# A change to a kernel

A Trainium2 kernel in Tile for eight cores. Each change is traced through the code before it is run; then its result is given, and at the end why.

## The inputs

From the reference program:

~~~python
kernel_name = 'mk_adj_ffn_d1_adj_r2_58df77'
~~~

The reference program's inputs, by name, type and shape, before any split over the cores:

~~~text
x: bfloat16 [3327, 256]
adj: bfloat16 [3327, 3327]
L0_gnn_W: bfloat16 [4, 64, 64]
L0_gnn_V: bfloat16 [4, 2, 64, 1]
L0_gnn_enc_bn_gamma: bfloat16 [256]
L0_gnn_enc_bn_beta: bfloat16 [256]
L0_gnn_enc_mlp_W: bfloat16 [256, 256]
L0_gnn_enc_mlp_b: bfloat16 [256]
L0_gnn_enc_mlp_bn_gamma: bfloat16 [256]
L0_gnn_enc_mlp_bn_beta: bfloat16 [256]
L0_gnn_dec_mlp_W: bfloat16 [256, 256]
L0_gnn_dec_mlp_b: bfloat16 [256]
L0_gnn_dec_mlp_bn_gamma: bfloat16 [256]
L0_gnn_dec_mlp_bn_beta: bfloat16 [256]
L0_ffn_Wg: bfloat16 [256, 8]
L0_ffn_bg: bfloat16 [8]
L0_ffn_W1: bfloat16 [8, 256, 1024]
L0_ffn_b1: bfloat16 [8, 1024]
L0_ffn_W2: bfloat16 [8, 1024, 256]
L0_ffn_b2: bfloat16 [8, 256]
~~~

## The kernel

This version passes the check below. Parts that the changes do not touch are left out, as marked.

~~~python
import concourse.bass as bass
import concourse.tile as tile
from concourse import mybir
dt = mybir.dt
ALU = mybir.AluOpType
AF = mybir.ActivationFunctionType
BF, F32 = dt.bfloat16, dt.float32
N, F, H = 3327, 256, 4
NT = 26
L = 416
# ... lines 11 to 16 stand in the diff
def kernel(tc, ins, outs):
    nc = tc.nc
    V, S, G, T = nc.vector, nc.scalar, nc.gpsimd, nc.tensor
    out = outs[0]
    pid = nc.partition_id()
    i0 = pid * 384
    c0 = nc.s_assert_within(3072 + 32 * pid - (pid // 4), 3072, 3295,
                            skip_runtime_bounds_check_because="pid is in range(8)")
    x, adj = ins["x"], ins["adj"]
    from contextlib import ExitStack
    es = ExitStack()
    with es:
        es.enter_context(nc.allow_low_precision(reason="bf16 intermediates"))
        cst = es.enter_context(tc.sbuf_pool(name="cst", bufs=1))
        sm = es.enter_context(tc.sbuf_pool(name="sm", bufs=1))
        big = es.enter_context(tc.sbuf_pool(name="big", bufs=1))
        W1 = big.tile([128, E, 2, FF], BF, name="W1")
# ... lines 34 to 36 left out
        W2a = big.tile([128, 4, 8, F], BF, name="W2a")
# ... lines 38 to 42 left out
        xl = cst.tile([128, 4, F], BF, name="xl")
        nc.sync.dma_start(out=xl[:, 0:3, :], in_=x[bass.ds(i0, 384), :].rearrange("(k p) f -> p k f", p=128))
        nc.sync.dma_start(out=xl[0:32, 3, :], in_=x[bass.ds(c0, 32), :])
        def load_adj(a, b):
            nc.sync.dma_start_transpose(out=P[:, a:b, 0, 0:384], in_=adj[bass.ds(i0, 384), a * 128:b * 128])
            nc.sync.dma_start_transpose(out=P[:, a:b, 0, 384:416], in_=adj[bass.ds(c0, 32), a * 128:b * 128])
# ... lines 49 to 52 left out
        for r in range(2):
            nc.scalar.dma_start(out=Vr[64 * r:64 * r + 64], in_=Vv[r].unsqueeze(0).to_broadcast([64, 2, 2, 64]))
        names = ["enc_bn_gamma", "enc_bn_beta", "enc_mlp_b", "enc_mlp_bn_gamma", "enc_mlp_bn_beta",
                 "dec_mlp_b", "dec_mlp_bn_gamma", "dec_mlp_bn_beta"]
        rows = p0p.tile([128, 128], BF, name="rows")
        We = p0p.tile([128, 2, F], BF, name="We")
        Wd = p0p.tile([128, 2, F], BF, name="Wd")
        Wg = cst.tile([128, 2, E], BF, name="Wg")
        bgb = cst.tile([128, E], BF, name="bgb")
        b2 = cst.tile([E, F], BF, name="b2")
        ident = cst.tile([128, 128], BF, name="ident")
        inv256 = p0p.tile([128, 128], BF, name="inv256")
        Wf = p00p.tile([128, 2, 8], F32, name="Wf")
        Wbd = p0p.tile([128, 2, 128], BF, name="Wbd")
        zero = p0p.tile([128, 128], BF, name="zero")
# ... lines 68 to 73 stand in the diff
        mvl = sm.tile([128, 4, 2], F32, name="mvl")
        warm = sm.tile([128, 4], F32, name="warm")
        warmb = cst.tile([128, L], BF, name="warmb")
        V.memset(warmb[:], 0.0)
        def rsqrt(dst, src_var, eps):
            V.tensor_scalar(dst, src_var, eps, None, ALU.add)
            G.tensor_tensor(dst, dst, mhalf[:, 0:dst.shape[1]], op=ALU.pow)
        with tc.psum_pool(name="acc", bufs=1) as accp:
            acc = [accp.tile([128, 512], F32, name=f"acc{c}") for c in range(2)]
            sums = accp.tile([128, 4, H], F32, name="sums")
            gram = accp.tile([128, 512], F32, name="gram")
            ps = tc.psum_pool(name="ps", bufs=2)
            psp = ps.__enter__()
            order = tc.manual_schedule(engines={nc.tensor.engine, nc.vector.engine, nc.scalar.engine})
            order.__enter__()
            G.memset(ident[:], 0.0)
            G.affine_select(out=ident[:], in_=ident[:], compare_op=ALU.not_equal, fill=1.0,
                            base=0, pattern=[[-1, 128]], channel_multiplier=1)
            G.memset(Wbd[:], 0.0)
# ... lines 93 to 96 left out
            G.memset(i256[:], 1.0 / 256)
            G.memset(mhalf[:], -0.5)
            G.memset(ones1[:], 1.0)
            V.memset(flags[:], 1.0)
            V.memset(flags[:, 4:5], 0.0)
            V.memset(rows[:], 0.0)
            V.memset(warm[:], 0.0)
            for c in range(2):
                for r in range(2):
                    q = slice(64 * r, 64 * r + 64)
                    G.tensor_copy(Wbd[q, c, r * 64:r * 64 + 64], Wn[q, c, :])
            prod = p00p.tile([128, 2, 2, 64], F32, name="prod")
            wvf = p00p.tile([128, 2, 2], F32, name="wvf")
            for w in range(2):
                V.tensor_tensor(prod[:, :, w, :], Wn[:], Vr[:, :, w, :], op=ALU.mult)
            V.reduce_sum(wvf[:], prod[:], axis=mybir.AxisListType.X)
            for r in range(2):
                for c in range(2):
                    q = slice(64 * r, 64 * r + 64)
# ... lines 116 to 118 left out
            xlT = cst.tile([128, 2, L], BF, name="xlT")
            tpl = [psp.tile([128, 512], BF, name=f"tpl{c}", tag="a") for c in range(2)]
            for c in range(2):
                for k, (l0, n) in enumerate(ITS):
                    T.transpose(tpl[c][:, l0:l0 + n], xl[:n, k, c * 128:(c + 1) * 128], ident[:n, :n])
                S.copy(xlT[:, c, :], tpl[c][:, 0:L])
# ... lines 125 to 127 left out
            for k, (l0, n) in enumerate(ITS):
                V.bn_stats(stl[:n, k, :], xl[:n, k, :])
            for k, (l0, n) in enumerate(ITS):
                V.bn_aggr(mvl[:n, k, :], stl[:n, k, :])
            rsl = sm.tile([128, 4], F32, name="rsl")
            tml = sm.tile([128, 4], F32, name="tml")
            V.tensor_scalar(tml[:], mvl[:, :, 1], 1e-5, None, ALU.add)
# ... lines 135 to 137 left out
            V.tensor_tensor(Wf[:], Wf[:], mwf[:].unsqueeze(1).to_broadcast([128, 2, 8]), op=ALU.subtract)
            V.tensor_copy(Wfc[:, 0], Wf[:])
            V.tensor_tensor(Wfc[:, 1], Wf[:], Wfc[:, 0], op=ALU.subtract)
            V.reciprocal(rsl[:], tml[:])
            fps = psp.tile([128, 4, 8], F32, name="fps", tag="b")
            for k, (l0, n) in enumerate(ITS):
                for i in range(4):
                    T.matmul(fps[:n, k, :], lhsT=xlT[:, i // 2, l0:l0 + n], rhs=Wfc[:, i % 2, i // 2, :],
                             start=(i == 0), stop=(i == 3))
            mw = psp.tile([128, F], F32, name="mw", tag="b")
            for c in range(2):
                T.matmul(mw[:, c * 128:c * 128 + 128], lhsT=inv256[:], rhs=Wbd[:, c, :], start=True, stop=True)
            fl = sm.tile([128, 2, 4, H], F32, name="fl")
# ... lines 151 to 157 left out
            with tc.collective(replica_groups=GROUPS, shared_outs=[F2[:, 0:24, :], F2c[:]], sems=1) as cc:
                (r1,) = cc.sems
                i1 = cc.remote_dma_broadcast_einops(F2[:, 0:24, :], fl[:, 1, 0:3, :], remote_sem=r1, repeat="R p k f -> S p (R k) f")
                i1 += cc.remote_dma_broadcast_einops(F2c[:], fl[0:32, 1, 3, :], remote_sem=r1, repeat="R p f -> S p R f")
                cc.wait_inc(r1, i1, acquire=[F2[:, 0:24, :], F2c[:]])
# ... lines 163 to 187 left out
            def emit_xw(k):
                l0, n = ITS[k]
# ... lines 190 to 237 left out
            with tc.collective(replica_groups=GROUPS, shared_outs=[XA[c][:, 0:24, :] for c in range(2)] +
                               [XwC[c][:] for c in range(2)], sems=1) as cc:
                (r2,) = cc.sems
                i2 = 0
                for c in range(2):
                    i2 += cc.remote_dma_broadcast_einops(XA[c][:, 0:24, :], XwL[:, c, 0:3, :], remote_sem=r2, repeat="R p k f -> S p (R k) f")
                    i2 += cc.remote_dma_broadcast_einops(XwC[c][:], XwL[0:32, c, 3, :], remote_sem=r2, repeat="R p f -> S p R f")
                cc.wait_inc(r2, i2, acquire=[XA[c][:, 0:24, :] for c in range(2)] + [XwC[c][:] for c in range(2)])
# ... lines 246 to 258 left out
            prm = cst.tile([128, 128], F32, name="prm")
# ... lines 260 to 264 left out
            Wgc = cst.tile([128, 2, 2, E], BF, name="Wgc")
# ... lines 266 to 269 left out
            eps5 = cst.tile([128, 1], F32, name="eps5")
            eps6 = cst.tile([128, 1], F32, name="eps6")
            G.memset(eps5[:], 1e-5)
            G.memset(eps6[:], 1e-6)
            def par(n, c):
                i = 2 * names.index(n) + c
                return prm[:, i:i + 1]
            def par2(n):
                i = 2 * names.index(n)
                return prm[:, i:i + 2]
            def prep0():
                V.tensor_copy(cnt[:], flags[:, bass.ds(pid, 1)])
                tp2 = psp.tile([128, 128], BF, name="tp2", tag="a")
                T.transpose(tp2[:], rows[:], ident[:])
                V.tensor_copy(prm[:], tp2[:])
                V.tensor_scalar(nb[:, 2:4], par2("dec_mlp_b"), -1.0, None, ALU.mult)
            def prep1():
                tp = psp.tile([128, 256], BF, name="tp", tag="a")
                for c in range(2):
                    T.transpose(tp[:, c * 128:(c + 1) * 128], Wbd[:, c, :], ident[:])
                V.tensor_copy(WbdT[:].rearrange("p a b -> p (a b)"), tp[:, 0:256])
            def prep2(src, dst):
                tp3 = psp.tile([128, 2, F], BF, name="tp3", tag="a")
                for a in range(2):
                    for c in range(2):
                        T.transpose(tp3[:, c, a * 128:(a + 1) * 128], src[:, a, c * 128:(c + 1) * 128], ident[:])
                V.tensor_copy(dst[:], tp3[:])
            def prep3():
                be1b = sm.tile([128, 2], BF, name="be1b")
# ... lines 299 to 304 left out
                V.tensor_tensor(benc[:], zb[:], par2("enc_mlp_b"), op=ALU.add)
                V.tensor_scalar(nb[:, 0:2], benc[:], -1.0, None, ALU.mult)
                V.tensor_scalar(cen[:], nb[:, 0:2], 0.0, None, ALU.max)
                V.tensor_scalar(zs[:], benc[:], 0.0, None, ALU.min)
                S.activation(zs[:], zs[:], AF.Exp)
            def prep4():
                V.tensor_tensor(cen[:], cen[:], zs[:], op=ALU.add)
                be2b = sm.tile([128, 2], BF, name="be2b")
                V.tensor_copy(be2b[:], par2("enc_mlp_bn_beta"))
                by = psp.tile([128, 2], F32, name="by", tag="a")
# ... lines 315 to 317 left out
            def prep5():
                mg = psp.tile([128, E], F32, name="mg", tag="a")
                for c in range(2):
                    T.matmul(mg[:], lhsT=inv256[:], rhs=Wg[:, c, :], start=(c == 0), stop=(c == 1))
                V.tensor_tensor(Wgb[:], Wg[:], mg[:].unsqueeze(1).to_broadcast([128, 2, E]), op=ALU.subtract)
                V.tensor_copy(Wgc[:, 0], Wgb[:])
                V.tensor_tensor(Wgc[:, 1], Wgb[:], Wgc[:, 0], op=ALU.subtract)
            ds, checked = {}, []
            def emit_check(t):
                d = chkp.tile([128, L], BF, name="d", bufs=4)
                V.tensor_scalar(d[:], P[:, t, 0, :], 0.0, 1.0, ALU.is_equal, ALU.subtract)
                G.tensor_tensor(d[:], d[:], P[:, t, 0, :], op=ALU.add)
                ds[t] = d
                checked.append(t)
            def emit_gram(t):
                d = ds.pop(t)
                for k, (l0, n) in enumerate(ITS):
                    T.matmul(gram[:n, l0:l0 + n], lhsT=d[:, l0:l0 + n], rhs=d[:, l0:l0 + n], start=False, stop=(t == NT - 1),
                             skip_group_check=True)
            def emit_flag():
                bad = chkp.tile([128, L], BF, name="bad")
                nbad = chkp.tile([128, 1], F32, name="nbad")
                nbadb = chkp.tile([128, 1], BF, name="nbadb")
                V.tensor_scalar(bad[:], gram[:, 0:L], 0.0, 0.0, ALU.not_equal, ALU.add, accum_out=nbad[:])
                V.tensor_copy(nbadb[:], nbad[:])
                fp = psp.tile([1, 1], F32, name="fp", tag="a")
                T.matmul(fp[:], lhsT=nbadb[:], rhs=ones1[:], start=True, stop=True)
                V.tensor_scalar(flag_i[:], fp[:], 0.0, None, ALU.not_equal)
            T.matmul(gram[:, 0:128], lhsT=zero[:], rhs=zero[:], start=True, stop=False, skip_group_check=True)
# ... lines 347 to 352 stand in the diff
            for t in range(NT):
                if 8 <= t < 24:
                    e = (t - 8) // 2
                    if t % 2 == 0:
                        G.tensor_copy(W1[0:1, e, 0, 0:1], P[0:1, t - 1, 0, 0:1])
                        nc.sync.dma_start(out=W1[:, e], in_=ins["L0_ffn_W1"][e].rearrange("(c p) f -> p c f", p=128))
                    elif e < 4:
                        G.tensor_copy(W2a[0:1, e, 0, 0:1], P[0:1, t - 1, 0, 0:1])
                        nc.sync.dma_start(out=W2a[:, e], in_=ins["L0_ffn_W2"][e].rearrange("(m p) f -> p m f", p=128))
                if t == 0:
                    emit_check(0)
                emit_mask(t)
                for _ in range(2 if t in (7, 10, 13, 16) else 1):
# ... lines 366 to 373 left out
                for tt in sorted(ds):
# ... lines 375 to 377 left out
                if t == 24:
                    flag = nc.values_load(flag_i[0:1, 0:1], min_val=0, max_val=1)
# ... lines 380 to 382 left out
            with tc.If(flag):
                with tc.sbuf_pool(name="slow", bufs=1) as sp:
# ... lines 385 to 387 left out
                    def at(tile, t):
                        return tile[:, t] if isinstance(t, int) else tile[:, bass.ds(t, 1)].squeeze(1)
                    def adj_t(t):
                        last = isinstance(t, int)
                        cols = slice(3199, 3327) if last else bass.ds(t * 128, 128)
                        nat = sp.tile([128, 4, 128], BF, name="nat")
                        nc.sync.dma_start(out=nat[:, 0:3, :], in_=adj[bass.ds(i0, 384), cols].rearrange("(k p) f -> p k f", p=128))
                        nc.sync.dma_start(out=nat[0:32, 3, :], in_=adj[bass.ds(c0, 32), cols])
                        tpa = psp.tile([128, 512], BF, name="tpa", tag="a")
                        for k, (l0, n) in enumerate(ITS):
                            T.transpose(tpa[:, l0:l0 + n], nat[:n, k, :], ident[:n, :n])
# ... lines 399 to 401 left out
                        if last:
                            V.memset(aT[0:1, :], 0.0)
                        V.tensor_scalar(pen[:], aT[:], 0.0, -3e38, ALU.is_equal, ALU.mult)
                        return aT, pen
                    def scores(t, c, aT, pen):
                        u = sp.tile([128, 2, L], F32, name="u")
                        V.tensor_tensor(u[:], F1b[:, 2 * c:2 * c + 2], at(F2, t)[:, 2 * c:2 * c + 2].unsqueeze(2).to_broadcast([128, 2, L]), op=ALU.add)
                        S.activation(u[:], u[:], AF.Tanh, scale=0.5)
                        V.tensor_scalar(u[:], u[:], 0.5, 0.5, ALU.mult, ALU.add)
                        V.tensor_tensor(u[:], u[:], aT[:].unsqueeze(1).to_broadcast([128, 2, L]), op=ALU.mult)
                        V.tensor_tensor(u[:], u[:], pen[:].unsqueeze(1).to_broadcast([128, 2, L]), op=ALU.add)
# ... lines 413 to 418 left out
                    def attend1(t):
# ... lines 420 to 423 left out
                        for c in range(2):
                            u = scores(t, c, aT, pen)
                            V.tensor_tensor(u[:], u[:], mx[:, 2 * c:2 * c + 2], op=ALU.subtract)
                            S.activation(u[:], u[:], AF.Exp)
# ... lines 428 to 432 left out
                            for r in range(2):
                                T.matmul(acc[c][64 * r:64 * r + 64, 0:L], lhsT=xa[:, 64 * r:64 * r + 64], rhs=Pt[:, r, :], start=False, stop=done,
                                         skip_group_check=True)
                                for k, (l0, n) in enumerate(ITS):
                                    T.matmul(sums[:n, k, 2 * c + r:2 * c + r + 1], lhsT=Pt[:, r, l0:l0 + n], rhs=ones1[:], start=False, stop=done,
                                             skip_group_check=True)
# ... lines 439 to 452 left out
                    T.matmul(sums[:].rearrange("p a b -> p (a b)"), lhsT=zero[:], rhs=zero[:, 0:16], start=True, stop=False,
                             skip_group_check=True)
                    for c in range(2):
                        for q in range(4):
                            T.matmul(acc[c][:, q * 128:q * 128 + 128], lhsT=zero[:], rhs=zero[:], start=(q == 0), stop=False,
                                     skip_group_check=True)
# ... lines 459 to 485 left out
        ps2 = es.enter_context(tc.psum_pool(name="ps2", bufs=1))
        order = tc.manual_schedule(engines={nc.tensor.engine, nc.vector.engine, nc.scalar.engine})
        order.__enter__()
        def keep_warm(n, tag):
            junk = ps2.tile([128, 512], F32, name="junk", tag=tag)
            for _ in range(n):
                T.matmul(junk[:, 0:L], lhsT=ident[:], rhs=warmb[:], start=True, stop=True)
        def load_table(func):
            S.activation(warm[:], warm[:], func)
# ... lines 495 to 504 left out
        def bn_exchange(st, tagn):
            al = sm.tile([128, 2, 8, 15], F32, name="al" + tagn)
            with tc.collective(replica_groups=GROUPS, shared_outs=[al[:]], sems=1) as cc:
                (recv,) = cc.sems
                inc = cc.remote_dma_broadcast_einops(al[:], st[:], remote_sem=recv, repeat="R p c f -> S p c R f")
                cc.wait_inc(recv, inc, acquire=[al[:]])
# ... lines 511 to 531 left out
        def two_banks(tag, bufs):
            return [ps2.tile([128, L], F32, name="zz", tag=tag, bufs=bufs) for _ in range(2)]
# ... lines 534 to 562 left out
        for c in range(2):
# ... lines 564 to 566 left out
            tn = ps2.tile([128, 4, 128], BF, name="tn", tag="tn", bufs=2)
# ... lines 568 to 580 left out
        with tc.collective(replica_groups=GROUPS, shared_outs=[XA[c][:, 0:24, :] for c in range(2)] + [hC[c][:] for c in range(2)], sems=3) as cc:
            s0, s1, s2 = cc.sems
            i0_ = cc.remote_dma_broadcast_einops(XAv[0][:, :, 0, :], hN[:, 0, 0, :], remote_sem=s0, repeat="R p f -> S p R f")
            i1_ = cc.remote_dma_broadcast_einops(XAv[0][:, :, 1:3, :], hN[:, 0, 1:3, :], remote_sem=s1, repeat="R p k f -> S p R k f")
            i1_ += cc.remote_dma_broadcast_einops(hC[0][:], hN[0:32, 0, 3, :], remote_sem=s1, repeat="R p f -> S p R f")
            i2_ = cc.remote_dma_broadcast_einops(XA[1][:, 0:24, :], hN[:, 1, 0:3, :], remote_sem=s2, repeat="R p k f -> S p (R k) f")
            i2_ += cc.remote_dma_broadcast_einops(hC[1][:], hN[0:32, 1, 3, :], remote_sem=s2, repeat="R p f -> S p R f")
            cc.wait_inc(s0, i0_, acquire=[XAv[0][:, :, 0, :]])
            cc.wait_inc(s1, i1_, acquire=[XAv[0][:, :, 1:3, :], hC[0][:]])
            cc.wait_inc(s2, i2_, acquire=[XA[1][:, 0:24, :], hC[1][:]])
# ... lines 591 to 593 left out
        gacc = [ps2.tile([128, 512], F32, name=f"gacc{c}", tag=f"gacc{c}") for c in range(2)]
        for c in range(2):
            for R in range(8):
                q = 32 * (R % 4)
                V.tensor_copy(XA[c][q:q + 32, 24 + R // 4, :], hC[c][:, R, :])
        def attend(c, ts, first, last):
            for t in ts:
                for r in (0, 64):
                    T.matmul(gacc[c][r:r + 64, 0:L], lhsT=XA[c][:, t, r:r + 64], rhs=P[:, t, 2 * c + r // 64, :],
                             start=(first and t == ts[0]), stop=(last and t == ts[-1]))
# ... lines 604 to 607 left out
        sm2b = sm.tile([128, 2, 2], BF, name="sm2b")
        V.tensor_copy(sm2b[:, :, 0], sm2[:])
        V.tensor_tensor(sm2b[:, :, 1], sm2[:], sm2b[:, :, 0], op=ALU.subtract)
        byp = ps2.tile([128, 2], F32, name="byp", tag="tn", bufs=2)
        byc = sm.tile([128, 3, 2], F32, name="bycs")
# ... lines 613 to 616 left out
        def norm(c):
            V.scalar_tensor_tensor(Gn[:, c, :], gacc[c][:, 0:L], sc2[:, c:c + 1], Rb[:, c, :], ALU.mult, ALU.mult)
        def heads(c):
            yps[c] = two_banks("tn", 2)
            for yp in yps[c]:
                T.matmul(yp[:], lhsT=WbdT[:, c, :], rhs=Gn[:, c, :], start=True, stop=True)
        def head_elu(c):
            ex = exps(yps[c][1][:], byc[:, 0, c:c + 1])
            rr = late.tile([128, L], F32, name="rr", tag="rr", bufs=2)
            V.tensor_scalar(rr[:], yps[c][0][:], byc[:, 1, c:c + 1], byc[:, 2, c:c + 1], ALU.max, ALU.add)
            V.scalar_tensor_tensor(Yc[:, c, :], ex[:], 1.0, rr[:], ALU.min, ALU.add)
            V.scalar_tensor_tensor(Yr[:, c, :], ex[:], 1.0, rr[:], ALU.min, ALU.add)
# ... lines 629 to 633 left out
        V.tensor_tensor(byc[:, 0, :], by0[:], byp[:], op=ALU.subtract)
        V.tensor_scalar(byc[:, 1, :], byc[:, 0, :], -1.0, None, ALU.mult)
        V.tensor_scalar(byc[:, 2, :], byc[:, 0, :], -1.0, None, ALU.add)
# ... lines 637 to 639 left out
        zz = [two_banks("mp", 4) for m in range(2)]
# ... lines 641 to 643 left out
        keep_warm(3, "gacc0")
        heads(1)
        keep_warm(6, "gacc0")
        head_elu(1)
        matvec(WdT, Yc, zz, 1)
        keep_warm(34, "gacc0")
        exx = [exps(zz[m][0][:], par("dec_mlp_b", m)) for m in range(2)]
        load_table(AF.Sqrt)
        h3 = cst.tile([128, 2, L], F32, name="h3", tag="hf", bufs=1)
        rrs = [late.tile([128, L], F32, name="rr", tag="rr", bufs=2) for c in range(2)]
        for c in range(2):
            V.scalar_tensor_tensor(rrs[c][:], zz[c][1][:], nb[:, 2 + c:3 + c], Yr[:, c, :], ALU.max, ALU.add)
        for c in range(2):
            V.scalar_tensor_tensor(h3[:, c, :], exx[c][:], 1.0, rrs[c][:], ALU.min, ALU.add)
        for c in range(2):
            bn_local(st3, h3[:, c, :], c)
        al3 = bn_exchange(st3, "3")
        sc3, mv3 = bn_coeffs(al3, "dec_mlp_bn_gamma", "3", True)
        sm3 = bn_mean(sc3, mv3, "3")
        sh3 = sm.tile([128, 2], F32, name="sh3")
# ... lines 664 to 867 stand in the diff
~~~

## The check

Each version is built for the chip and then run in the instruction-level simulator with its race detector on. The run must end, and the outputs must be finite and agree with the reference within bounds. A version can fail by a data race, a semaphore race, a deadlock, NaN or inf, wrong values, a read of memory that it has not written, or a refusal by the build. The simulator fills memory that was never written with NaN and refuses most reads of bytes that still belong to an earlier tile. Tile gives a tile its slot at its first write; tiles of one tag take their slots in the order in which the code first writes them, while other ready work may be reordered; a deadlock over slots is found when the kernel is built.

## Change 1, to the kernel above

~~~diff
--- before.py
+++ after.py
@@ -11,6 +11,7 @@
 E = 8
 FF = 1024
 GROUPS = [list(range(8))]
+CAP = 160
 ITS = [(0, 128), (128, 128), (256, 128), (384, 32)]
 def input_shard_spec():
     return {}
@@ -68,6 +69,10 @@
         i256 = cst.tile([128, 1], BF, name="i256")
         mhalf = cst.tile([128, 32], F32, name="mhalf")
         ones1 = cst.tile([128, 1], BF, name="ones1")
+        onesq = cst.tile([128, 128], BF, name="onesq")
+        tri = cst.tile([128, 128], BF, name="tri")
+        slots = cst.tile([128, CAP], BF, name="slots")
+        myslot = cst.tile([128, 2], F32, name="myslot")
         flags = cst.tile([128, 8], F32, name="flags")
         cnt = cst.tile([128, 1], F32, name="cnt")
         stl = sm.tile([128, 4, 6], F32, name="stl")
@@ -347,6 +352,13 @@
             T.matmul(gram[:, 128:256], lhsT=zero[:], rhs=zero[:], start=False, stop=False, skip_group_check=True)
             T.matmul(gram[:, 256:384], lhsT=zero[:], rhs=zero[:], start=False, stop=False, skip_group_check=True)
             T.matmul(gram[:, 384:512], lhsT=zero[:], rhs=zero[:], start=False, stop=False, skip_group_check=True)
+            G.memset(onesq[:], 1.0)
+            G.affine_select(out=tri[:], in_=onesq[:], compare_op=ALU.is_gt, fill=0.0, base=0, pattern=[[1, 128]],
+                            channel_multiplier=-1)
+            G.iota(slots[:], pattern=[[1, CAP]], base=1, channel_multiplier=0, allow_small_or_imprecise_dtypes=True)
+            G.iota(myslot[:, 0:1], pattern=[[0, 1]], base=1, channel_multiplier=1, allow_small_or_imprecise_dtypes=True)
+            for q in range(4):
+                G.tensor_scalar(myslot[32 * q:32 * q + 32, 1:2], myslot[32 * q:32 * q + 32, 0:1], 128.0 - 32 * q, None, ALU.add)
             preps = {12: prep0, 13: prep1, 14: lambda: prep2(We, WeT), 15: lambda: prep2(Wd, WdT), 16: prep3, 18: prep4, 19: prep5}
             T.matmul(sums[:].rearrange("p a b -> p (a b)"), lhsT=zero[:], rhs=zero[:, 0:16], start=True, stop=False,
                      skip_group_check=True)
@@ -664,204 +676,259 @@
         V.tensor_tensor(sh3[:], par2("dec_mlp_bn_beta"), sm3[:], op=ALU.subtract)
         Pg.__exit__(None, None, None)
         ff = es.enter_context(tc.tile_pool(name="ff", bufs=1, side="right"))
-        TG = ((0, 256, (0, 1)), (256, 160, (2, 3)))
         x2 = ff.tile([128, 2, L], F32, name="x2")
         x2h = ff.tile([128, 2, L], BF, name="x2h")
         x2l = ff.tile([128, 2, L], BF, name="x2l")
         sq = ff.tile([128, 2, L], BF, name="sq")
-        xfT = ff.tile([128, 2, L], BF, name="xfT")
-        cT = ff.tile([E, L], BF, name="cT")
-        cb = ff.tile([128, E, L], BF, name="cb")
         W2b = ff.tile([128, 4, 8, F], BF, name="W2b")
-        def prepare(g):
-            t0, tn_, ks = TG[g]
-            sl = slice(t0, t0 + tn_)
-            parts = ((slice(0, 2), 128),) if g == 0 else ((slice(0, 1), 128), (slice(1, 2), 32))
-            loc = [(j, ITS[k][0], ITS[k][1]) for j, k in enumerate(ks)]
-            for c in range(2):
-                V.scalar_tensor_tensor(x2[:, c, sl], h3[:, c, sl], sc3[:, c:c + 1], xlT[:, c, sl], ALU.mult, ALU.add)
-            yield
-            for c in range(2):
-                S.activation(sq[:, c, sl], x2[:, c, sl], AF.Square, bias=sh3[:, c:c + 1])
-                V.tensor_scalar(x2h[:, c, sl], x2[:, c, sl], sh3[:, c:c + 1], None, ALU.add)
-            yield
-            yield
-            mq = ps2.tile([128, 2, 2], F32, name="mq", tag="tn", bufs=2)
-            if g:
-                V.memset(mq[:], 1.0)
-            for i, src in enumerate((x2h, sq)):
-                for j, l0, n in loc:
-                    for c in range(2):
-                        T.matmul(mq[:n, i, j:j + 1], lhsT=src[:, c, l0:l0 + n], rhs=i256[:], start=(c == 0), stop=(c == 1))
-            yield
-            for c in range(2):
-                V.scalar_tensor_tensor(x2l[:, c, sl], x2[:, c, sl], sh3[:, c:c + 1], x2h[:, c, sl], ALU.add, ALU.subtract)
-            mean = sm.tile([128, 2], F32, name=f"mean{g}")
-            var = sm.tile([128, 2], F32, name=f"var{g}")
-            rm = sm.tile([128, 2, 2], F32, name=f"rm{g}")
-            V.tensor_copy(mean[:], mq[:, 0, :])
-            V.tensor_tensor(var[:], mean[:], mean[:], op=ALU.mult)
-            V.tensor_tensor(var[:], mq[:, 1, :], var[:], op=ALU.subtract)
-            if g == 0:
-                S.activation(rm[:, 0, :], var[:], AF.Sqrt, bias=eps5[:])
-                load_table(AF.Exp)
-            else:
-                rsqrt(rm[:, 0, :], var[:], 1e-5)
-            yield
-            lgp = ps2.tile([128, 2, E], F32, name="lgp", tag="tn", bufs=2)
-            for j, l0, n in loc:
-                for c in range(2):
-                    for i, (a, w) in enumerate(((x2h, 0), (x2h, 1), (x2l, 0))):
-                        T.matmul(lgp[:n, j, :], lhsT=a[:, c, l0:l0 + n], rhs=Wgc[:, w, c, :],
-                                 start=(c == 0 and i == 0), stop=(c == 1 and i == 2))
-            yield
-            if g == 0:
-                V.reciprocal(rm[:, 0, :], rm[:, 0, :])
-            rmh = sm.tile([128, 2, 2, 2], BF, name=f"rmh{g}")
-            V.tensor_copy(rmh[:, 0, 0], rm[:, 0])
-            V.tensor_tensor(rm[:, 1, :], rm[:, 0, :], mean[:], op=ALU.mult)
-            V.tensor_tensor(rmh[:, 1, 0], rm[:, 0], rmh[:, 0, 0], op=ALU.subtract)
-            V.tensor_copy(rmh[:, 0, 1], rm[:, 1])
-            lg = sm.tile([128, 2, E], F32, name=f"lg{g}")
-            top = sm.tile([128, 2, E], F32, name=f"top{g}")
-            comb = sm.tile([128, 2, E], F32, name=f"comb{g}")
-            msk = sm.tile([128, 2, E], F32, name=f"msk{g}")
-            if g:
-                V.memset(lg[:], 0.0)
-            for kk, n in parts:
-                nk = kk.stop - kk.start
-                V.tensor_tensor(lg[:n, kk, :], lgp[:n, kk, :], rm[:n, 0, kk].unsqueeze(2).to_broadcast([n, nk, E]), op=ALU.mult)
-            V.tensor_tensor(rmh[:, 1, 1], rm[:, 1], rmh[:, 0, 1], op=ALU.subtract)
-            for kk, n in parts:
-                nk = kk.stop - kk.start
-                V.tensor_tensor(lg[:n, kk, :], lg[:n, kk, :], bgb[:n, :].unsqueeze(1).to_broadcast([n, nk, E]), op=ALU.add)
-            yield
-            yield
-            rmt = ps2.tile([128, 2, 256], F32, name="rmt", tag=("mp", "tn")[g], bufs=(4, 2)[g])
-            rmp = [rmt[:, i, :] for i in range(2)]
-            for i in range(2):
-                for j, l0, n in loc:
-                    for w in range(2):
-                        T.matmul(rmp[i][:, l0 - t0:l0 - t0 + n], lhsT=rmh[:n, w, i, j:j + 1].to_broadcast([n, 128]), rhs=ident[:n, :n],
-                                 start=(w == 0), stop=(w == 1))
-            yield
-            xts = []
-            for c in range(2):
-                xt = ff.tile([128, 256], F32, name="xt", bufs=2)
-                V.scalar_tensor_tensor(xt[:, :tn_], x2[:, c, sl], sh3[:, c:c + 1], rmp[0][:, :tn_], ALU.add, ALU.mult)
-                V.max(out=top[:, c, :], in_=lg[:, c, :])
-                xts.append(xt)
-            V.tensor_tensor(comb[:], lg[:], top[:, :, 0:1].to_broadcast([128, 2, E]), op=ALU.subtract)
-            S.activation(comb[:], comb[:], AF.Exp)
-            yield
-            for c in range(2):
-                V.tensor_tensor(xfT[:, c, sl], xts[c][:, :tn_], rmp[1][:, :tn_], op=ALU.subtract)
-            V.tensor_tensor(msk[:], lg[:], top[:, :, 1:2].to_broadcast([128, 2, E]), op=ALU.is_ge)
-            V.tensor_tensor(comb[:], comb[:], msk[:], op=ALU.mult)
-            den = sm.tile([128, 2], F32, name=f"den{g}")
-            V.reduce_sum(den[:], comb[:], axis=mybir.AxisListType.X)
-            V.reciprocal(den[:], den[:])
-            combb = sm.tile([128, 2, E], BF, name=f"combb{g}")
-            V.tensor_tensor(combb[:], comb[:], den[:].unsqueeze(2).to_broadcast([128, 2, E]), op=ALU.mult)
-            yield
-            yield
-            yield
-            for e in range(E):
-                cbp = ps2.tile([128, 256], F32, name="cbp", tag="tn", bufs=2)
-                for j, l0, n in loc:
-                    T.matmul(cbp[:, l0 - t0:l0 - t0 + n], lhsT=combb[:n, j, e:e + 1].to_broadcast([n, 128]), rhs=ident[:n, :n],
-                             start=True, stop=True)
-                S.copy(cb[:, e, t0:t0 + tn_], cbp[:, :tn_])
-                yield
-            tn = ps2.tile([E, 256], BF, name="tn3", tag="tn", bufs=2)
-            for j, l0, n in loc:
-                T.transpose(tn[:, l0 - t0:l0 - t0 + n], combb[:n, j, :], ident[:n, :n])
-            S.copy(cT[:, t0:t0 + tn_], tn[:, :tn_])
-            yield
-        gA, gB, gO = prepare(0), prepare(1), None
-        for step in range(13):
-            next(gA)
-            if step in (6, 9):
-                keep_warm(6, "gacc0")
+        xN = ff.tile([128, 4, F], BF, name="xN")
+        x2N = ff.tile([128, 4, F], F32, name="x2N")
+        KN = ((slice(0, 3), 128), (slice(3, 4), 32))
+        mq = ps2.tile([128, 2, 4], F32, name="mq", tag="mp", bufs=4)
+        lgp = ps2.tile([128, 4, E], F32, name="lgp", tag="mp", bufs=4)
+        V.memset(mq[:], 1.0)
+        V.memset(lgp[:], 0.0)
+        for c in range(2):
+            V.scalar_tensor_tensor(x2[:, c, :], h3[:, c, :], sc3[:, c:c + 1], xlT[:, c, :], ALU.mult, ALU.add)
+        for c in range(2):
+            S.activation(sq[:, c, :], x2[:, c, :], AF.Square, bias=sh3[:, c:c + 1])
+            V.tensor_scalar(x2h[:, c, :], x2[:, c, :], sh3[:, c:c + 1], None, ALU.add)
         for e in range(4):
             G.tensor_copy(W2b[0:1, e, 0, 0:1], x2h[0:1, 1, 0:1])
             nc.sync.dma_start(out=W2b[:, e], in_=ins["L0_ffn_W2"][4 + e].rearrange("(m p) f -> p m f", p=128))
-        ob = ff.tile([128, 4, F], BF, name="ob")
-        oA = ff.tile([128, 16, F], BF, name="oA")
-        oB = ff.tile([128, 8, F], BF, name="oB")
-        oC = ff.tile([32, 8, F], BF, name="oC")
-        ys = []
-        pend, raw = [], []
+        for i, src in enumerate((x2h, sq)):
+            for k, (l0, n) in enumerate(ITS):
+                for c in range(2):
+                    T.matmul(mq[:n, i, k:k + 1], lhsT=src[:, c, l0:l0 + n], rhs=i256[:], start=(c == 0), stop=(c == 1))
+        for c in range(2):
+            V.scalar_tensor_tensor(x2l[:, c, :], x2[:, c, :], sh3[:, c:c + 1], x2h[:, c, :], ALU.add, ALU.subtract)
+        def node_major(src):
+            th = [ps2.tile([128, 2, F], BF, name="th", tag="tn", bufs=2) for _ in range(2)]
+            for k, (l0, n) in enumerate(ITS):
+                for c in range(2):
+                    T.transpose(th[k // 2][:n, k % 2, c * 128:(c + 1) * 128], src[:, c, l0:l0 + n], ident[:])
+            return th
+        th = node_major(x2h)
+        for k, (l0, n) in enumerate(ITS):
+            for c in range(2):
+                for i, (a, w) in enumerate(((x2h, 0), (x2h, 1), (x2l, 0))):
+                    T.matmul(lgp[:n, k, :], lhsT=a[:, c, l0:l0 + n], rhs=Wgc[:, w, c, :],
+                             start=(c == 0 and i == 0), stop=(c == 1 and i == 2))
+        keep_warm(6, "gacc0")
+        mean = sm.tile([128, 4], F32, name="mean")
+        var = sm.tile([128, 4], F32, name="var")
+        rs = sm.tile([128, 4], F32, name="rs")
+        V.tensor_copy(mean[:], mq[:, 0, :])
+        V.tensor_tensor(var[:], mean[:], mean[:], op=ALU.mult)
+        V.tensor_tensor(var[:], mq[:, 1, :], var[:], op=ALU.subtract)
+        S.activation(rs[:], var[:], AF.Sqrt, bias=eps5[:])
+        load_table(AF.Exp)
+        V.reciprocal(rs[:], rs[:])
+        lg = sm.tile([128, 4, E], F32, name="lg")
+        top = sm.tile([128, 4, E], F32, name="top")
+        comb = sm.tile([128, 4, E], F32, name="comb")
+        msk = sm.tile([128, 4, E], BF, name="msk")
+        posf = sm.tile([128, 4, E], F32, name="posf")
+        posb = sm.tile([128, 4, E], BF, name="posb")
+        pos4 = ff.tile([128, 4, E, 32], BF, name="pos4")
+        combb = sm.tile([128, 4, E], BF, name="combb")
+        den = sm.tile([128, 4], F32, name="den")
+        over = sm.tile([1, 2], F32, name="over")
+        over_i = sm.tile([1, 1], dt.int32, name="over_i")
+        V.tensor_tensor(lg[:], lgp[:], rs[:].unsqueeze(2).to_broadcast([128, 4, E]), op=ALU.mult)
+        V.tensor_tensor(lg[:], lg[:], bgb[:].unsqueeze(1).to_broadcast([128, 4, E]), op=ALU.add)
+        for k in range(4):
+            V.max(out=top[:, k, :], in_=lg[:, k, :])
+        V.tensor_tensor(msk[:], lg[:], top[:, :, 1:2].to_broadcast([128, 4, E]), op=ALU.is_ge)
+        pp = ps2.tile([128, 5, E], F32, name="pp", tag="mp", bufs=4)
+        V.memset(pp[:], 0.0)
+        for k, (l0, n) in enumerate(ITS):
+            for kk in range(k):
+                T.matmul(pp[:n, k, :], lhsT=onesq[:, :n], rhs=msk[:, kk, :], start=(kk == 0), stop=False)
+            T.matmul(pp[:n, k, :], lhsT=tri[:n, :n], rhs=msk[:n, k, :], start=(k == 0), stop=True)
+        for k, (l0, n) in enumerate(ITS):
+            T.matmul(pp[0:1, 4, :], lhsT=onesq[:n, 0:1], rhs=msk[:n, k, :], start=(k == 0), stop=(k == 3))
+        keep_warm(5, "gacc0")
+        for k, (l0, n) in enumerate(ITS):
+            V.tensor_scalar(xN[:n, k, :], th[k // 2][:n, k % 2, :], mean[:n, k:k + 1], rs[:n, k:k + 1], ALU.subtract, ALU.mult)
+        V.scalar_tensor_tensor(posf[:], pp[:, 0:4, :], 1.0, msk[:], ALU.add, ALU.mult)
+        St, Gt, hs, Yg, gs = {}, {}, {}, {}, {}
+        def one_hot(e):
+            St[e] = ff.tile([128, 4, CAP], BF, name="St", bufs=6)
+            for k, (l0, n) in enumerate(ITS):
+                V.tensor_scalar(St[e][:n, k, :], slots[:n, :], posf[:n, k, e:e + 1], None, ALU.is_equal)
+        def gather(e):
+            xg = ps2.tile([128, 2, CAP], F32, name="xg", tag="mp", bufs=4)
+            for c in range(2):
+                for k, (l0, n) in enumerate(ITS):
+                    T.matmul(xg[:, c, :], lhsT=xN[:n, k, c * 128:(c + 1) * 128], rhs=St[e][:n, k, :], start=(k == 0), stop=(k == 3))
+            xs = ff.tile([128, 2, CAP], BF, name="xs", bufs=2)
+            S.copy(xs[:], xg[:])
+            return xs
+        def back(i, rows, col):
+            pb = ps2.tile([128, L], F32, name="pb", tag="mp", bufs=4)
+            for k, (l0, n) in enumerate(ITS):
+                T.matmul(pb[:, l0:l0 + n], lhsT=rows(k, n), rhs=ident[:n, :n], start=True, stop=True)
+            Gt[i] = ff.tile([128, L], BF, name="Gt", bufs=3)
+            V.tensor_scalar(Gt[i][:], pb[:], myslot[:, col:col + 1], None, ALU.is_equal)
+        def gates(i, parts):
+            Yg[i] = ps2.tile([128, 264], F32, name="Yg", tag="tn", bufs=2)
+            for q, e, s0, s1 in parts:
+                for k, (l0, n) in enumerate(ITS):
+                    T.matmul(Yg[i][q:q + s1 - s0, 256:257], lhsT=St[e][:n, k, s0:s1], rhs=combb[:n, k, e:e + 1],
+                             start=(k == 0), stop=(k == 3))
+            gs[i] = ff.tile([128, 1], F32, name="gs", bufs=3)
+            V.tensor_copy(gs[i][:], Yg[i][:, 256:257])
+        Ys, yb = {}, []
+        def leave(i):
+            Ys[i] = ff.tile([128, F], BF, name="Ys", bufs=2)
+            S.mul(Ys[i][:], Yg[i][:, 0:F], gs[i][:, 0:1])
+        def scatter(i, first, last):
+            if first:
+                yb.extend(ps2.tile([128, 2, F], F32, name=f"y{j}", tag=f"gacc{j}") for j in range(2))
+            for k, (l0, n) in enumerate(ITS):
+                T.matmul(yb[k // 2][:n, k % 2, :], lhsT=Gt[i][:, l0:l0 + n], rhs=Ys[i][:], start=(first and k % 2 == 0), stop=last,
+                         skip_group_check=True)
+        def W2(e):
+            return (W2a if e < 4 else W2b)[:, e % 4]
+        one_hot(0)
+        xs = gather(0)
+        V.reduce_max(over[:, 0:1], pp[0:1, 4, :], axis=mybir.AxisListType.X)
+        V.tensor_scalar(over_i[:], over[:, 0:1], CAP + 0.5, None, ALU.is_gt)
+        V.tensor_tensor(comb[:], lg[:], top[:, :, 0:1].to_broadcast([128, 4, E]), op=ALU.subtract)
+        S.activation(comb[:], comb[:], AF.Exp)
+        V.tensor_copy(posb[:], posf[:])
+        def gate_values():
+            V.tensor_tensor(comb[:], comb[:], msk[:], op=ALU.mult)
+            V.reduce_sum(den[:], comb[:], axis=mybir.AxisListType.X)
+            V.reciprocal(den[:], den[:])
+            V.tensor_tensor(combb[:], comb[:], den[:].unsqueeze(2).to_broadcast([128, 4, E]), op=ALU.mult)
+        cT = ff.tile([E, L], BF, name="cT")
+        pend = []
         def down(item):
-            g, e, m, hT = item
-            tn_ = TG[g][1]
-            for c in range(2):
-                T.matmul(ys[g][:, c, :tn_], lhsT=(W2a if e < 4 else W2b)[:, e % 4, m, c * 128:(c + 1) * 128], rhs=hT[:, :tn_],
-                         start=(e == 0 and m == 0 and c == 0), stop=(e == 7 and m == 7), skip_group_check=True)
-        def emit_out(g):
-            t0, tn_, ks = TG[g]
-            y = ys[g]
-            oT = ff.tile([128, 2, 256], BF, name="oT", bufs=2)
-            for c in range(2):
-                V.scalar_tensor_tensor(oT[:, c, :tn_], x2[:, c, t0:t0 + tn_], sh3[:, c:c + 1], y[:, c, :tn_], ALU.add, ALU.add)
-                yield
-            for j, k in enumerate(ks):
-                l0, n = ITS[k]
-                tnp = ps2.tile([128, F], BF, name="tno", tag="tn", bufs=2)
+            e, m = item
+            T.matmul(Yg[e][:, 0:F], lhsT=hs[e][:, m, 0:128], rhs=W2(e)[:, m, :], start=(m == 0), stop=(m == 7))
+            if m == 7:
+                leave(e)
+                if e % 4 == 3:
+                    R = e // 4
+                    gates(8 + R, [(32 * j, 4 * R + j, 128, CAP) for j in range(4)])
+                    for mm in range(8):
+                        for j in range(4):
+                            T.matmul(Yg[8 + R][32 * j:32 * j + 32, 0:F], lhsT=hs[4 * R + j][:, mm, 128:CAP], rhs=W2(4 * R + j)[:, mm, :],
+                                     start=(mm == 0), stop=(mm == 7))
+                    leave(8 + R)
+        flag2 = None
+        for e in range(E):
+            hs[e] = ff.tile([128, 8, CAP], BF, name="hs", bufs=5)
+            for m in range(8):
+                u = ps2.tile([128, CAP], F32, name="u", tag="mp", bufs=4)
                 for c in range(2):
-                    T.transpose(tnp[:n, c * 128:(c + 1) * 128], oT[:, c, l0 - t0:l0 - t0 + n], ident[:])
-                (S.copy if j else V.tensor_copy)(ob[:n, k, :], tnp[:n, :])
-                yield
-            if g == 0:
-                with tc.collective(replica_groups=GROUPS, shared_outs=[oA[:]], sems=1) as cc:
-                    inc1 = cc.remote_dma_broadcast_einops(oA[:], ob[:, 0:2, :], remote_sem=cc.sems[0], repeat="R p k f -> S p (R k) f")
-                    cc.wait_inc(cc.sems[0], inc1, acquire=[oA[:]])
-                nc.sync.dma_start(out=out[0:3072, :].rearrange("(r k p) f -> k p r f", k=3, p=128)[0], in_=oA[:, 0:16:2, :])
-                nc.sync.dma_start(out=out[0:3072, :].rearrange("(r k p) f -> k p r f", k=3, p=128)[1], in_=oA[:, 1:16:2, :])
-            else:
-                with tc.collective(replica_groups=GROUPS, shared_outs=[oB[:], oC[:]], sems=1) as cc:
-                    inc1 = cc.remote_dma_broadcast_einops(oB[:], ob[:, 2, :], remote_sem=cc.sems[0], repeat="R p f -> S p R f")
-                    inc1 += cc.remote_dma_broadcast_einops(oC[:], ob[0:32, 3, :], remote_sem=cc.sems[0], repeat="R p f -> S p R f")
-                    cc.wait_inc(cc.sems[0], inc1, acquire=[oB[:], oC[:]])
-                nc.sync.dma_start(out=out[0:3072, :].rearrange("(r k p) f -> k p r f", k=3, p=128)[2], in_=oB[:])
-                nc.scalar.dma_start(out=out[3072:3200, :].rearrange("(r p) f -> p r f", p=32), in_=oC[:, 0:4, :])
-                nc.scalar.dma_start(out=out[3200:3231, :], in_=oC[1:32, 4, :])
-                nc.scalar.dma_start(out=out[3231:3327, :].rearrange("(r p) f -> p r f", p=32), in_=oC[:, 5:8, :])
-        for g, (t0, tn_, ks) in enumerate(TG):
-            y = ps2.tile([128, 2, 256], F32, name=f"y{g}", tag=f"gacc{g}")
-            ys.append(y)
-            gO = emit_out(0)
-            for i in range(64):
-                e, m = i // 8, i % 8
-                up_ = ps2.tile([128, 256], F32, name="up_", tag="mp", bufs=4)
-                for c in range(2):
-                    T.matmul(up_[:, :tn_], lhsT=W1[:, e, c, m * 128:(m + 1) * 128], rhs=xfT[:, c, t0:t0 + tn_], start=(c == 0), stop=(c == 1))
-                b1c = prm[:, 64 + i:65 + i]
-                hr = ff.tile([128, 256], BF, name="hr", bufs=6)
-                if i % 4 == 3 and (g or i >= 32):
-                    V.tensor_scalar(hr[:, :tn_], up_[:, :tn_], b1c, 0.0, ALU.add, ALU.max)
+                    T.matmul(u[:], lhsT=W1[:, e, c, m * 128:(m + 1) * 128], rhs=xs[:, c, :], start=(c == 0), stop=(c == 1))
+                b1c = prm[:, 64 + 8 * e + m:65 + 8 * e + m]
+                if m % 3 == 2:
+                    V.tensor_scalar(hs[e][:, m, :], u[:], b1c, 0.0, ALU.add, ALU.max)
                 else:
-                    S.activation(hr[:, :tn_], up_[:, :tn_], AF.Relu, bias=b1c)
-                raw.append((e, m, hr))
-                if g == 0 and (i in (2, 3) or (i % 4 == 1 and i > 4)):
-                    next(gA, None)
-                while raw and (g or i > 1):
-                    e_, m_, h_ = raw.pop(0)
-                    hT = ff.tile([128, 256], BF, name="hT", bufs=8)
-                    V.tensor_tensor(hT[:, :tn_], h_[:, :tn_], cb[:, e_, t0:t0 + tn_], op=ALU.mult)
-                    pend.append((g, e_, m_, hT))
-                if len(pend) > 5:
+                    S.activation(hs[e][:, m, :], u[:], AF.Relu, bias=b1c)
+                pend.append((e, m))
+                if m == 0:
+                    if e == 0:
+                        gate_values()
+                    if e < 7:
+                        one_hot(e + 1)
+                if m == 1:
+                    back(e, lambda k, n: posb[:n, k, e:e + 1].to_broadcast([n, 128]), 0)
+                if m == 2:
+                    gates(e, [(0, e, 0, 128)])
+                if m == 4 and e < 7:
+                    nxt = gather(e + 1)
+                if m == 5 and e > 0:
+                    scatter(e - 1, e == 1, False)
+                if m == 6 and e == 4:
+                    scatter(8, False, False)
+                if e == 2 and m == 3:
+                    V.tensor_copy(pos4[:], posb[:].unsqueeze(3).to_broadcast([128, 4, E, 32]))
+                if e in (3, 6) and m == 6:
+                    R = e // 4
+                    back(8 + R, lambda k, n: pos4[:n, k, 4 * R:4 * R + 4, :].rearrange("p a b -> p (a b)"), 1)
+                if len(pend) > 3:
                     down(pend.pop(0))
-                if g == 0 and i >= 8 and i % 5 in (0, 3):
-                    next(gB, None)
-                if g == 1 and i >= 8 and i % 3 == 2:
-                    next(gO, None)
-                if i == 60:
+                if e == 5 and m == 3:
+                    flag2 = nc.values_load(over_i[0:1, 0:1], min_val=0, max_val=1)
+                if e == 5 and m == 7:
+                    tc_ = ps2.tile([E, L], BF, name="tc", tag="mp", bufs=4)
+                    for k, (l0, n) in enumerate(ITS):
+                        T.transpose(tc_[:, l0:l0 + n], combb[:n, k, :], ident[:n, :n])
+                    S.copy(cT[:], tc_[:])
+                if e == 6 and m == 3:
+                    for k, (l0, n) in enumerate(ITS):
+                        T.matmul(yb[k // 2][:n, k % 2, :], lhsT=cT[:, l0:l0 + n], rhs=b2[:], start=False, stop=False, skip_group_check=True)
+                if e in (1, 2) and m in (0, 2, 4, 6):
+                    k = m // 2
+                    l0, n = ITS[k]
+                    tl = ps2.tile([128, F], BF, name="tl", tag="mp", bufs=4)
                     for c in range(2):
-                        T.matmul(y[:, c, :tn_], lhsT=b2[:, c * 128:(c + 1) * 128], rhs=cT[:, t0:t0 + tn_], start=False, stop=False,
-                                 skip_group_check=True)
+                        T.transpose(tl[:n, c * 128:(c + 1) * 128], (x2h, x2l)[e - 1][:, c, l0:l0 + n], ident[:])
+                    if e == 1:
+                        S.copy(x2N[:n, k, :], tl[:n, :])
+                    else:
+                        V.tensor_tensor(x2N[:n, k, :], x2N[:n, k, :], tl[:n, :], op=ALU.add)
+            if e < 7:
+                xs = nxt
         while pend:
             down(pend.pop(0))
-        for _ in emit_out(1):
-            pass
+        scatter(7, False, False)
+        scatter(9, False, True)
         order.__exit__(None, None, None)
+        with tc.If(flag2):
+            xfT = ff.tile([128, 2, L], BF, name="xfT")
+            hd = ff.tile([128, 8, L], BF, name="hd")
+            ya = ff.tile([128, 4, F], F32, name="ya")
+            for c in range(2):
+                tx = ps2.tile([128, L], BF, name="tx", tag="tn", bufs=2)
+                for k, (l0, n) in enumerate(ITS):
+                    T.transpose(tx[:, l0:l0 + n], xN[:n, k, c * 128:(c + 1) * 128], ident[:n, :n])
+                V.tensor_copy(xfT[:, c, :], tx[:])
+            for k, (l0, n) in enumerate(ITS):
+                yd = ps2.tile([128, F], F32, name="yd", tag="tn", bufs=2)
+                T.matmul(yd[:n, :], lhsT=cT[:, l0:l0 + n], rhs=b2[:], start=True, stop=True)
+                V.tensor_copy(ya[:n, k, :], yd[:n, :])
+            w1e = ff.tile([128, 2, FF], BF, name="w1e")
+            w2e = ff.tile([128, 8, F], BF, name="w2e")
+            b1e = ff.tile([128, 8], F32, name="b1e")
+            ce = ff.tile([128, 4], F32, name="ce")
+            for half in range(2):
+                with tc.For_i(0, 4, 1) as ei:
+                    V.tensor_copy(w1e[:].unsqueeze(1), W1[:, bass.ds(ei + 4 * half, 1)])
+                    V.tensor_copy(w2e[:].unsqueeze(1), (W2b if half else W2a)[:, bass.ds(ei, 1)])
+                    V.tensor_copy(b1e[:], prm[:, bass.ds(64 + 32 * half + ei * 8, 8)])
+                    for kk, n in KN:
+                        V.tensor_copy(ce[:n, kk].unsqueeze(2), combb[:n, kk, bass.ds(ei + 4 * half, 1)])
+                    for m in range(8):
+                        u = ps2.tile([128, L], F32, name="ud", tag="mp", bufs=4)
+                        for c in range(2):
+                            T.matmul(u[:], lhsT=w1e[:, c, m * 128:(m + 1) * 128], rhs=xfT[:, c, :], start=(c == 0), stop=(c == 1))
+                        S.activation(hd[:, m, :], u[:], AF.Relu, bias=b1e[:, m:m + 1])
+                    for k, (l0, n) in enumerate(ITS):
+                        yd = ps2.tile([128, F], F32, name="yd", tag="tn", bufs=2)
+                        for m in range(8):
+                            T.matmul(yd[:n, :], lhsT=hd[:, m, l0:l0 + n], rhs=w2e[:, m, :], start=(m == 0), stop=(m == 7))
+                        V.scalar_tensor_tensor(ya[:n, k, :], yd[:n, :], ce[:n, k:k + 1], ya[:n, k, :], ALU.mult, ALU.add)
+            for k, (l0, n) in enumerate(ITS):
+                V.tensor_copy(yb[k // 2][:n, k % 2, :], ya[:n, k, :])
+        ob = ff.tile([128, 4, F], BF, name="ob")
+        oA = [ff.tile([128, 8, F], BF, name=f"oA{k}") for k in range(3)]
+        oC = ff.tile([32, 8, F], BF, name="oC")
+        for k, (l0, n) in enumerate(ITS):
+            V.tensor_tensor(ob[:n, k, :], yb[k // 2][:n, k % 2, :], x2N[:n, k, :], op=ALU.add)
+        with tc.collective(replica_groups=GROUPS, shared_outs=[o[:] for o in oA] + [oC[:]], sems=3) as cc:
+            inc = [cc.remote_dma_broadcast_einops(oA[k][:], ob[:, k, :], remote_sem=cc.sems[k], repeat="R p f -> S p R f") for k in range(3)]
+            inc[2] += cc.remote_dma_broadcast_einops(oC[:], ob[0:32, 3, :], remote_sem=cc.sems[2], repeat="R p f -> S p R f")
+            for k in range(3):
+                cc.wait_inc(cc.sems[k], inc[k], acquire=[oA[k][:]] + ([oC[:]] if k == 2 else []))
+        ov = out[0:3072, :].rearrange("(r k p) f -> k p r f", k=3, p=128)
+        for k in range(3):
+            nc.sync.dma_start(out=ov[k], in_=oA[k][:])
+        nc.scalar.dma_start(out=out[3072:3200, :].rearrange("(r p) f -> p r f", p=32), in_=oC[:, 0:4, :])
+        nc.scalar.dma_start(out=out[3200:3231, :], in_=oC[1:32, 4, :])
+        nc.scalar.dma_start(out=out[3231:3327, :].rearrange("(r p) f -> p r f", p=32), in_=oC[:, 5:8, :])
~~~

### Trace

1. Hunks in order.
 - Hunk 1 adds `CAP = 160`.
 - Hunk 2 adds `onesq`, `tri`, `slots`, `myslot` in `cst`.
 - Hunk 3 fills them on GpSimd.
 - Hunk 4 replaces the dense expert stage. It has routing in `mq`, `lgp`, `pp` (tag `mp`, 4 banks); node-major `th` and the `Yg` accumulators (tag `tn`, 2 banks); results `yb` (`gacc0`, `gacc1`); rings `St` 6, `hs` 5, `Gt` 3, `gs` 3, `Ys` 2, `xs` 2; a conditional dense path under `flag2`; and one output collective with three semaphores.

2. Constants. `affine_select` with `pattern=[[1, 128]]`, `channel_multiplier=-1`, `is_gt` keeps 1 where j − p > 0. So `lhsT=tri` yields, for node j, the count of p < j. `slots` holds 1..160, exact in bf16. `myslot[:,0]` is p+1. Column 1 adds 128 − 32q, giving p=0 → 129, p=31 → 160, p=32 → 33+96 = 129, p=127 → 128+32 = 160. The quadrant starts 0, 32, 64, 96 touch SBUF only, so GpSimd is allowed. All are written before any reader.

3. Are rows 32..127 of block k=3 ever read unwritten? `V.memset(mq[:], 1.0)` gives mean 1 and var 1−1 = 0 there, and the Sqrt with bias 1e-5 keeps the reciprocal finite. `V.memset(lgp[:], 0.0)` makes `lg` equal `bgb`. `pp` is zeroed too, so `posf`, `posb`, `comb` and `den` are finite on all rows. Matmuls take `[:n]`, and `xN`, `St`, `x2N`, `ob` are written and read only on `[:n]`. The top maximum gives Exp(0)=1 under a mask of 1, so `den` is at least 1. No NaN source here.

4. Memsets followed by `start=True` matmuls in one bank: the Trainium skill's PSUM page says `first_mm` clears bits, not data, so untouched rows keep the memset. Groups in `mq`, `lgp` and `pp` run one after another. In `pp`, column k=0 has `start` on `tri`; k=3 has start at kk=0, then kk=1,2, then `tri[:32,:32]`. Row 4 of `pp` is its own later group. Each is closed before the next start.

5. Positions. `posf=(pp+1)*msk` is 1-based for chosen nodes and 0 otherwise, and 0 matches no slot. `posb` rounds above 256, but a rounded value stays above 160, so it cannot equal a slot. Row 4 of `pp` holds the totals; above 160.5 sets `over_i`. Without overflow every position is in 1..160, split 1..128 and 129..160.

6. Tag `mp` order: `zz` (4) is read by `exps` and the `rrs` operations before `mq` is first written. Then come `mq`, `lgp`, `pp`, `xg` for expert 0, then `u`. `mq` and `lgp` are consumed before `u`. `pp` is last read by `reduce_max`, emitted before the loop. Every later `u`, `pb`, `tl`, `xg`, `tc_` is read immediately after its writer. No cycle.

7. Tag `tn`: does `Yg[8]` deadlock against `Yg[3]` and `Yg[4]`? `pend` exceeds 3 first at (0,3), so (e,0) pops at (e,3) and (e−1,7) at (e,2). At (4,2) `gates(4)` takes the slot of `Yg[2]`, left at (3,2). Then `down((3,7))` emits `leave(3)`, and `gates(8)` takes that slot. `leave(8)` follows at once, so `Yg[5]` at (5,2) has a free slot while `Yg[4]` still waits for its last matmul. At the tail `Yg[7]` leaves before `gates(9)`. The `th` pair is freed by the `xN` operations before `Yg[0]`. Closed.

8. Interleaved groups in `Yg[8]`: for mm=0, four starts at partitions 0, 32, 64, 96. The PSUM page says groups in different quadrants of a bank are independent, so start j=1 spares j=0. The gate column 256 keeps its data after `start` in columns 0:256; only its bit is cleared, and no later matmul adds to it. The row-0, 128-row tile is shared by all four, so no two row tiles write at once. M=32 at start 96 is a legal column tile.

9. Rings.
 - `St`: at (4,0) 0..5 are live, six; `St[6]` at (5,0) needs `St[0]`, last read by `gates(8)` at (4,2).
 - `hs`: `hs[5]` at (5,0) needs `hs[0]`, last read at (4,2).
 - `Gt`: at (4,1) indices 3, 8, 4 are live, three, with `Gt[2]` scattered at (3,5). At (7,1) they are 6, 9, 7, with 5 scattered at (6,5).
 - `Ys`: 3 and 8 live at (4,2), scattered at (4,5) and (4,6), before `Ys[4]` at (5,2).
 - `gs`: 3, 4, 8 use three.
 - `xs`: two live at most, since `gather(e+1)` at m=4 replaces the copy of e−1.
 All fit, and each releasing reader is emitted earlier in its engine's order.

10. `yb` accumulation. `scatter(0, True, False)` at (1,5): yb[0] k=0 starts and clears the bank, and k=1 without start finds clear bits and overwrites. yb[1] k=2 starts on 128 partitions, and k=3 overwrites on 32. Scatters 1..9 and the bias matmul at (6,3) add. `cT` is copied at (5,7), before that. The tally is 0..7, 8 at (4,6), and 9 last. Each expert's rows 0..127 and 128..159 are counted once.

11. Orientation of `gather`: out[f, slot] = sum over nodes of xN·St, four blocks in sequence per c. `xg[:,1]` starts after c=0 is closed. `down` has hs[e][:,m,0:128] as lhsT, giving slot × F. Scatter gives node × F with `Gt` [slot, node]. Bias columns `64 + 8*e + m` reach 127. `x2N` = x2h at e=1 plus x2l at e=2, whole before `ob`. Consistent with the removed arithmetic.

12. Table and scalar legality: `S.mul` takes an fp32 [128,1] scale. VectorE instructions here take at most one PSUM input: posf `pp` with SBUF `msk`; `ob` `yb` with `x2N`; `x2N` `tl` with SBUF. The bf16 PSUM tiles are transposes only, with unit step and even runs.

13. Conditional path: `xfT` from `xN`, `ya` seeded with the bias, two loops of four experts with `ds(ei + 4*half)` reaching 7 and `64+32+24+8` = 128 columns. `ce` is written on `[:n]`, read on `[:n]`. `yb` is overwritten on the same rows that `ob` reads. Cores may differ in `flag2`, yet the collective stands after the block on all of them.

14. Output: `oA[k][p,r]` → rows r·384+k·128+p. `oC` is sliced as in the removed code. Semaphores 0..2 have separate increments, with `oC` counted in the third and acquired there.

15. Space: `ff` rises from about 63.5 KB to about 98 KB per partition (`hs` 12800, `St` 7680, `oA` 12288, the dense path about 20.6 KB). The sizes of the pools live alongside and what `Pg` frees stand in left-out lines, so the total cannot be formed. It remains the main open risk.

16. Forecast: no printed line yields a race, a slot cycle, a NaN or a wrong sum. The riskiest new access is `Yg[8 + R]`, squeezed into two `tn` banks; it is closed by `leave(e)` standing before `gates(8 + R, ...)`. A pass is expected, with a build refusal for space the likeliest alternative.

Verdict before the run: it passes the check (chance of passing: 72 in 100).

### Result

The version passed the check.

## Why change 1 passed

A near version deadlocked:

~~~text
concourse.bass_interp.DeadlockException: Deadlock detected!
Tile Yg_2360 (needed by I-2361, InstMatmult from kernel.py::778) is waiting for a slot of tag 'tn' of pool 'ps2' (bufs=2); all of that tag's slots are held by th_2216, th_2217.
If the tiles on a line above must be live at the same time, raise bufs= for their tag or give some of them another tag.
Core 0, ins I-2362, InstMatmult from kernel.py::778 deadlocked waiting for instruction I-2361, InstMatmult from kernel.py::778 to start in instruction I-2362
Core 0, ins I-2363, InstMatmult from kernel.py::778 deadlocked waiting for instruction I-2362, InstMatmult from kernel.py::778 to start in instruction I-2363
[cut]
~~~

From that version to this one:

~~~diff
--- before.py
+++ after.py
@@ -794,4 +794,6 @@
         one_hot(0)
         xs = gather(0)
+        V.reduce_max(over[:, 0:1], pp[0:1, 4, :], axis=mybir.AxisListType.X)
+        V.tensor_scalar(over_i[:], over[:, 0:1], CAP + 0.5, None, ALU.is_gt)
         V.tensor_tensor(comb[:], lg[:], top[:, :, 0:1].to_broadcast([128, 4, E]), op=ALU.subtract)
         S.activation(comb[:], comb[:], AF.Exp)
@@ -862,17 +864,14 @@
                     for k, (l0, n) in enumerate(ITS):
                         T.matmul(yb[k // 2][:n, k % 2, :], lhsT=cT[:, l0:l0 + n], rhs=b2[:], start=False, stop=False, skip_group_check=True)
-                if e == 0 and m == 3:
-                    for k, (l0, n) in enumerate(ITS):
-                        S.copy(x2N[:n, k, :], th[k // 2][:n, k % 2, :])
-                if e == 1 and m in (2, 4, 6, 7):
-                    k = (2, 4, 6, 7).index(m)
+                if e in (1, 2) and m in (0, 2, 4, 6):
+                    k = m // 2
                     l0, n = ITS[k]
                     tl = ps2.tile([128, F], BF, name="tl", tag="mp", bufs=4)
                     for c in range(2):
-                        T.transpose(tl[:n, c * 128:(c + 1) * 128], x2l[:, c, l0:l0 + n], ident[:])
-                    V.tensor_tensor(x2N[:n, k, :], x2N[:n, k, :], tl[:n, :], op=ALU.add)
-                if e == 1 and m == 1:
-                    V.reduce_max(over[:, 0:1], pp[0:1, 4, :], axis=mybir.AxisListType.X)
-                    V.tensor_scalar(over_i[:], over[:, 0:1], CAP + 0.5, None, ALU.is_gt)
+                        T.transpose(tl[:n, c * 128:(c + 1) * 128], (x2h, x2l)[e - 1][:, c, l0:l0 + n], ident[:])
+                    if e == 1:
+                        S.copy(x2N[:n, k, :], tl[:n, :])
+                    else:
+                        V.tensor_tensor(x2N[:n, k, :], x2N[:n, k, :], tl[:n, :], op=ALU.add)
             if e < 7:
                 xs = nxt
~~~

The change could most easily have broken at the two banks of tag `tn`. `th_2216` and `th_2217` fill both, and the first `Yg` is written at e=0, m=2, by `gates(e, [(0, e, 0, 128)])`. So every read of one `th` tile must come before that write, and every read of the other before `Yg[1]` is written at e=1, m=2.

In this version the only reads are the `V.tensor_scalar(xN[:n, k, :], th[k // 2]...` lines, emitted before the expert loop. `x2N` is rebuilt by fresh transposes of `x2h` into `tl` on tag `mp`: copied at e=1, with the `x2l` part added at e=2.

The near version still had `S.copy(x2N[:n, k, :], th[k // 2][:n, k % 2, :])` at e=0, m=3, after that `Yg` write. TensorE, VectorE and ScalarE are under `tc.manual_schedule`. The first `Yg` matmul waited for a `th` slot. The copies that would free it stood, in ScalarE's order, behind the m=3 `S.activation(hs[e][:, m, :], u[:], AF.Relu, bias=b1c)`, and the matmuls that write its `u` stood behind that `Yg` matmul in TensorE's order. The message names the blocked tile, the tag and both holders; the rest of the cycle is read from the code.

The rule: a tile's first write needs a slot whose earlier tile, if any, has had its last use (here, for the `th` tiles, the last read). The `reduce_max` of `pp` was also moved ahead of the loop, which frees that `mp` bank early in the same way. Whether its old place alone would deadlock is not run.

On a chip. No chip run of this version is shown, and a pass in the simulator leaves that open.

The trace in hindsight. The forecast was right. Step 7 decided it: "The `th` pair is freed by the `xN` operations before `Yg[0]`." Step 6 placed the last read of `pp` before the loop.

Step 9 holds: recounted, `Gt` never has more than three tiles live.

Step 8's "no two row tiles write at once" holds, since all rows start at 0.

Step 15 rested on left-out lines; the build's pass settles the space doubt. Whether the run took the `flag2` path is not printed.

To carry over. When a later accumulator takes over a full PSUM tag under a manual schedule, check that every read of the tiles holding its slots is emitted before the accumulator's first write, including reads placed a few loop trips later.
